# Quantised vision transformer layer with batch norm and routed experts

A Trainium2 kernel in raw Bass, and a series of changes to it. Each change is traced through the code, then its result is given.

The kernel embeds 16 images as 576 tokens in six tiles of 96, runs 12-head attention on rounded operands, applies a batch norm, and then a shared expert and routed experts with six choices per token. Each engine has its own hand-written stream, and semaphores such as `cT_ready`, `mean_done` and `sq_ready` carry every order between engines. TensorE results go through the eight banks of `ps`: the output projection uses banks 4 to 6, the batch sum over `r` bank 7 and the sum of squares bank 6. ScalarE and VectorE read the banks, round, and write the operands of the next product to SBUF. At several points `keep_busy` issues matmuls on the zeroed tile `idle`, whose results are not used, to keep TensorE active.

## The inputs

The reference program's inputs, by name, type and shape:

~~~text
x: float32 [16, 3, 96, 96]
L0_tok_conv_w: float32 [192, 3, 16, 16]
L0_tok_conv_b: float32 [192]
L0_tok_pos_table: float32 [1024, 192]
L0_attn_w_in: float32 [576, 192]
L0_attn_w_out: float32 [192, 192]
L0_ffn_Wg: float32 [128, 192]
L0_ffn_e_bias: float32 [128]
L0_ffn_W_gate_up: float32 [128, 192, 928]
L0_ffn_W_down: float32 [128, 464, 192]
L0_ffn_Wsg: float32 [192, 928]
L0_ffn_Wsu: float32 [192, 928]
L0_ffn_Wsd: float32 [928, 192]
~~~

## The kernel

This version passes the check below. Parts that the changes do not touch are left out, as marked.

~~~python
from contextlib import ExitStack
import numpy as np
import concourse.bass as bass
from concourse import mybir
F32 = mybir.dt.float32
BF16 = mybir.dt.bfloat16
I32 = mybir.dt.int32
U32 = mybir.dt.uint32
ALU = mybir.AluOpType
ACT = mybir.ActivationFunctionType
AX = mybir.AxisListType
RMAX = bass.bass_isa.ReduceOp.max
IMAGES, CHANNELS, SIDE, PATCH = 16, 3, 96, 16
GRID = SIDE // PATCH
SEQ = GRID * GRID
TOKENS = IMAGES * SEQ
PIXELS = CHANNELS * PATCH * PATCH
PIX_CHUNKS = PIXELS // 128
D = 192
HALF = D // 2
TABLE_SIDE = 32
BUSY_LOAD, BUSY_NORM, BUSY_BATCH, BUSY_MEAN, BUSY_NORM2, BUSY_ITEMS = 6, 16, 10, 4, 18, 3
TT = 96
NT = TOKENS // TT
HEADS, HD = 12, 16
HEADS_HALF = HEADS // 2
PAIRS = IMAGES // 2
DVE_PAIRS, POOL_PAIRS = 2, 3
BN_BY_DVE = 3
SLOT = 64
ROW = HEADS * SEQ
REP = 3
GROUPS = HEADS // REP
E, TOPK, CAP, INNER = 128, 6, 192, 464
WIDE = 2 * INNER
DOWN_FULL = 3
DOWN_REST = INNER - DOWN_FULL * 128
KEPT_MAX = TOKENS * TOPK
XROWS = KEPT_MAX + TT
XCOLS = D + 2
ITEMS_MAX = E + KEPT_MAX // (TT + 1)
PASSES_MAX = ITEMS_MAX // 2 + 1
STEPS, LAG = 2 * NT, 2
RANKS_STEP, TABLES_STEP = 2, 4
POOL_STEPS, POOL_AMID, DVE_FROM_TILE = 6, 2, 3
TABLE = ITEMS_MAX + 7
RING = 4
NOWHERE = 65536.0
TAKEN = -1e30
ROUTE_SCALE = 2.5
MAGIC = 12582912.0
QMAX = 127.0
TINY = 1e-8
EPS = 1e-5
C_IDENT = 0
C_BEFORE = 128
C_ONES = 256
C_POS = 384
C_COUNT = C_POS + TOKENS
C_HEADK = C_COUNT + TABLE
C_HEADV = C_HEADK + HEADS_HALF * SEQ
C_INDEX = C_HEADV + REP * SEQ
C_END = C_INDEX + 3
def constants():
    c = np.zeros((128, C_END), np.float32)
    c[:, C_IDENT:C_IDENT + 128] = np.eye(128)
    c[:, C_BEFORE:C_BEFORE + 128] = np.triu(np.ones((128, 128)), 1)
    c[:, C_ONES:C_ONES + 128] = 1
    for t in range(TOKENS):
        down, across = t % SEQ // GRID, t % GRID
        quarter = 2 * (down // (GRID // 2)) + across // (GRID // 2)
        c[SEQ // 4 * quarter + down % (GRID // 2) * (GRID // 2) + across % (GRID // 2), C_POS + t] = 1
    c[SEQ, C_POS:C_POS + TOKENS] = 1
    c[:, C_COUNT:C_COUNT + TABLE] = np.arange(TABLE)
    for p in range(HALF):
        h = p // HD
        c[p, C_HEADK + h * SEQ:C_HEADK + (h + 1) * SEQ] = 1
        c[p, C_HEADV + h % REP * SEQ:C_HEADV + (h % REP + 1) * SEQ] = 1
    c[:, C_INDEX] = np.arange(128)
    c[:, C_INDEX + 2] = np.arange(128) + TOKENS
    return c
def table_steps():
    edges = np.arange(1.0 / TABLE_SIDE, 1.0, 1.0 / TABLE_SIDE, dtype=np.float32)
    at = np.arange(0.0, 1.0 - 1e-6, 1.0 / GRID, dtype=np.float32)
    return [int(v) for v in np.searchsorted(edges, at, side="right")]
def vit_tower(nc, patches, conv_w, conv_b, pos_table, w_in, w_out, w_gate, e_bias,
              w_gate_up, w_down, ws_gate, ws_up, ws_down, consts, out):
    steps = table_steps()
    x_rows = nc.dram_tensor("x_rows", [XROWS, XCOLS], F32).ap()
    sums = [nc.dram_tensor(name, [TOKENS + TT, D], F32).ap() for name in ("sums_even", "sums_odd")]
    with ExitStack() as ctx:
        def sem(name):
            return ctx.enter_context(nc.semaphore(name))
        def keep(name, shape, dt=F32):
            return ctx.enter_context(nc.sbuf_tensor(name, shape, dt))
        cst = keep("cst", [128, C_END])
        ident = cst[:, C_IDENT:C_IDENT + 128]
        before = cst[:, C_BEFORE:C_BEFORE + 128]
        ones = cst[:, C_ONES:C_ONES + 128]
        count = cst[:, C_COUNT:C_COUNT + TABLE]
        ident_b = keep("ident_b", [128, 128], BF16)
        before_b = keep("before_b", [128, 128], BF16)
        ones_b = keep("ones_b", [128, 128], BF16)
        h = keep("h", [TT, NT, D])
        wg = keep("wg", [HALF, 2, E])
        bias = keep("bias", [TT, E])
        sh_gu = keep("sh_gu", [HALF, 2, 2, WIDE])
        sh_d = keep("sh_d", [128, 2, DOWN_FULL + 1, D])
        stat = keep("stat", [TT, NT, 6])
        mv = keep("mv", [TT, NT, 2])
        nrm = keep("nrm", [TT, 4, NT])
        zrow = keep("zrow", [TT, XCOLS])
        am = keep("am", [128, 12])
        gm = keep("gm", [128, 12])
        sc = keep("sc", [128, 40])
        magic = keep("magic", [128, 1])
        minus_magic = keep("minus_magic", [128, 1])
        spare = keep("spare", [1, 1])
        idle = keep("idle", [128, 512], BF16)
        ps = ctx.enter_context(nc.psum_tensor("ps", [128, 8, 512], F32))
        def bank_b(i, n):
            return ps[:, i, 0:n // 2].bitcast(BF16)
        with ExitStack() as part:
            def attn(name, shape, dt=F32):
                return part.enter_context(nc.sbuf_tensor(name, shape, dt))
            xp = attn("xp", [128, NT, PIX_CHUNKS, TT])
            cw = attn("cw", [128, PIX_CHUNKS, D])
            pos = attn("pos", [SEQ + 1, D])
            z = attn("z", [TT, NT, D])
            zT = attn("zT", [HALF, 2, TOKENS])
            wi = attn("wi", [HALF, 2, 3 * D])
            wi_q = attn("wi_q", [HALF, 2, 3 * D])
# ... lines 133 to 160 left out
        def moe(name, shape, dt=F32):
            return ctx.enter_context(nc.sbuf_tensor(name, shape, dt))
# ... lines 163 to 206 left out
        def col(i, p=128):
            return sc[0:p, i:i + 1]
# ... lines 209 to 241 left out
        def both(name):
            return [sem(name + "_even"), sem(name + "_odd")]
# ... lines 244 to 254 left out
        def half_rows(dram, a):
            rows = TOKENS // 2
            return dram[a * rows:(a + 1) * rows, :].rearrange("(t p) d -> p t d", p=TT)
        def half_tiles(a):
            return slice(a * NT // 2, (a + 1) * NT // 2)
        def shared_turned(n):
            return (4, innerT) if n == STEPS - 1 else (2, sh_iT)
        def product_ready(n):
            return (sh_in_ready[0], n + 1) if n < POOL_STEPS else (sh_in_ready[1], n - POOL_STEPS + 1)
# ... lines 264 to 267 left out
        def load_positions(engine, a):
            run = step * (quarter_side - 1) + 1
            table = pos_table.rearrange("(a r b c) d -> a b r c d", a=2, r=half_side, b=2)
            for b in range(2):
                first = quarter_side ** 2 * (2 * a + b)
                engine.dma_start(pos[first:first + quarter_side ** 2, :], table[a, b, 0:run:step, 0:run:step, :]).then_inc(ld_pos[a], 16)
        @block.sync
        def _(sp):
            sp.dma_start(cw[:], conv_w).then_inc(ld_conv, 16)
            for t in range(NT):
                sp.dma_start(xp[:, t, :, :], patches[:, t, :, :]).then_inc(ld_pix[t], 16)
            sp.dma_start(wi[:], w_in).then_inc(ld_wi, 16)
            sp.dma_start(wo[:], w_out).then_inc(ld_wo, 16)
            sp.dma_start(cst[:, 0:C_POS], consts[:, 0:C_POS]).then_inc(ld_const, 16)
            sp.dma_start(cst[:, C_COUNT:C_END], consts[:, C_COUNT:C_END]).then_inc(ld_const, 16)
            for i in range(2):
                part = slice(i * INNER, (i + 1) * INNER)
                sp.dma_start(sh_gu[:, i, :, 0:INNER], ws_gate[:, part].rearrange("(c p) n -> p c n", p=HALF)).then_inc(ld_shared, 16)
                sp.dma_start(sh_gu[:, i, :, INNER:WIDE], ws_up[:, part].rearrange("(c p) n -> p c n", p=HALF)).then_inc(ld_shared, 16)
                full = ws_down[i * INNER:i * INNER + DOWN_FULL * 128, :]
                sp.dma_start(sh_d[:, i, 0:DOWN_FULL, :], full.rearrange("(c p) n -> p c n", p=128)).then_inc(ld_shared, 16)
                sp.dma_start(sh_d[0:DOWN_REST, i, DOWN_FULL, :], ws_down[i * INNER + DOWN_FULL * 128:(i + 1) * INNER, :]).then_inc(ld_shared, 16)
            sp.wait_ge(tables_ready, 1)
            sp.wait_ge(rows_zeroed, 16)
            expert_pairs = sp.value_load(tab[0:1, 4, 1:2], min_val=1, max_val=E // 2)
            def load_expert(order, j):
                expert = sp.value_load(tab[0:1, 2, bass.ds(order, 1)], min_val=0, max_val=E - 1)
                free_at = sp.value_load(tab[0:1, 3, bass.ds(order, 1)], min_val=1, max_val=ITEMS_MAX + 2)
                sp.wait_ge(yy_done, free_at)
                sp.nop()
                slot = (order + 1) % RING
                sp.dma_start(r_gu[:, bass.ds(slot, 1), :].rearrange("p a (c n) -> p (a c) n", c=2),
                             w_gate_up[bass.ds(expert, 1)].rearrange("a (c p) n -> p (a c) n", p=HALF)).then_inc(gu_loaded[j], 16)
                sp.dma_start(r_d[:, bass.ds(slot, 1), 0:DOWN_FULL * D].rearrange("p a (c n) -> p (a c) n", n=D),
                             w_down[bass.ds(expert, 1), 0:DOWN_FULL * 128, :].rearrange("a (c p) n -> p (a c) n", p=128)).then_inc(d_loaded[j], 16)
                sp.dma_start(r_d[0:DOWN_REST, bass.ds(slot, 1), DOWN_FULL * D:(DOWN_FULL + 1) * D].rearrange("p a n -> p (a n)"),
                             w_down[bass.ds(expert, 1), DOWN_FULL * 128:INNER, :].rearrange("a p n -> p (a n)")).then_inc(rest_loaded[j], 16)
            def expert_landed(j, loads):
                for part in (d_loaded, rest_loaded, gu_loaded):
                    sp.wait_ge(part[j], 16 * loads)
                sp.sem_inc(weights_ready, 1)
            load_expert(0, 0)
            with sp.Fori(0, expert_pairs) as i:
                load_expert(2 * i + 1, 1)
                expert_landed(0, i + 1)
                load_expert(2 * i + 2, 0)
                expert_landed(1, i + 1)
            expert_landed(0, expert_pairs + 1)
            passes = sp.value_load(tab[0:1, 4, 2:3], min_val=1, max_val=PASSES_MAX)
            evens = sp.value_load(tab[0:1, 4, 3:4], min_val=1, max_val=ITEMS_MAX // 2 + 1)
            for j in range(2):
                sp.wait_ge(y_added[j], 16 * (evens, passes)[j] + 16)
                sp.nop()
                for a in range(2):
                    sp.dma_start(last[:, j, half_tiles(a), :], half_rows(sums[j], a)).then_inc(last_loaded[a][j], 16)
            sp.wait_ge(last_added, 1)
            sp.dma_start(half_rows(out, 0), last[:, 0, half_tiles(0), :]).then_inc(stored[0], 16)
            sp.wait_ge(x_loaded[1], 16 * passes + 16)
            sp.wait_ge(y_added[0], 16 * passes + 16)
            sp.sem_inc(all_landed, 1)
            for a in range(2):
                sp.wait_ge(stored[a], 16)
# ... lines 330 to 340 left out
            def all_max(first, width=1):
                n[0] += 1
                pool.wait_ge(amax, n[0])
                pool.partition_all_reduce(gm[:, first:first + width], am[:, first:first + width], 128, RMAX).then_inc(gmax, 1)
# ... lines 345 to 371 left out
            def shared_product(n):
                pool.wait_ge(sh_silu, n + 1)
                pool.wait_ge(sh_u_ready, n + 1)
                if n >= LAG:
                    pool.wait_ge(sh_T_done, n - LAG + 1)
                pool.tensor_tensor(sh_i[:, n % LAG, :], sh_g[:, n % LAG, :], sh_u[:, n % LAG, :], ALU.mult).then_inc(sh_in_ready[0], 1)
# ... lines 378 to 403 left out
        def _(act):
# ... lines 405 to 422 left out
            def out_of_psum(g):
                m, half = g // 2, g % 2
                act.wait_ge(proj_done, g + 1)
                act.activation(qkv[:, m, half * 288:(half + 1) * 288], ps[0:HALF, g % 8, 0:288], ACT.Copy).then_inc(proj_copied, 1)
# ... lines 427 to 436 left out
                act.wait_ge(s_done, p + 1)
                act.activation(s[:, p, :], ps[:, p, 0:ROW], ACT.Copy).then_inc(s_copied, 1)
            act.wait_ge(v_scaled, 1)
            act.activation(qkv[:, 4:6, :], qkv[:, 4:6, :], ACT.Identity, bias=magic[0:HALF, :], scale=col(V_I, HALF)).then_inc(v_shift, 1)
            act.wait_ge(v_shift, 1)
            for kc in range(2):
                act.activation(v_q[:, kc, :], qkv[:, 4 + kc, :], ACT.Identity, bias=minus_magic[0:HALF, :]).then_inc(v_rounded, 1)
            act.activation(spare[:], zrow[0:1, 0:1], ACT.Exp)
            act.wait_ge(scaled, 5)
            for p in range(DVE_PAIRS, PAIRS):
                act.activation(s[:, p, :], s[:, p, :], ACT.Identity, bias=magic[:, :], scale=col(S_I)).then_inc(s_shift, 1)
            for p in range(PAIRS):
                act.wait_ge(s_diff, p + 1)
                act.activation(s[:, p, :], s[:, p, :], ACT.Exp, scale=col(S_S)).then_inc(e_done, 1)
            for i in range(4):
                act.wait_ge(v_turned, i + 1)
                act.activation(v_blk[:, 4 * i:4 * i + 4, :], bank_b(4 + i, 4 * D)[0:REP * SEQ, :].rearrange("p (b c) -> p b c", b=4), ACT.Copy).then_inc(vblk_ready, 1)
            for p in range(PAIRS):
                act.wait_ge(aT_done, p + 1)
                act.activation(aT[:, p, :, :, 0:SEQ],
                               bank_b(p % 4, 512)[0:REP * SEQ, :].rearrange("p (g i q) -> p g i q", g=GROUPS, i=2)[:, :, :, 0:SEQ],
                               ACT.Copy).then_inc(aT_ready, 1)
            act.wait_ge(scaled, 3)
            act.activation(zq, z[:, :, :], ACT.Identity, bias=magic[0:TT, :], scale=col(Z_I, TT)).then_inc(z_shift, 1)
            act.wait_ge(scaled, 7)
            for p in range(0, PAIRS, 2):
                act.activation(c_t[:, p:p + 2, :], ps[:, 4 + p // 2, 0:2 * D].rearrange("p (a c) -> p a c", a=2),
                               ACT.Identity, bias=magic[:, :], scale=col(C_I)).then_inc(c_shift, 1)
            for p in range(PAIRS):
                act.wait_ge(cT_done, p + 1)
                act.activation(cT[:, :, 2 * p * SEQ:2 * (p + 1) * SEQ].rearrange("p c (i q) -> p c i q", i=2),
                               bank_b(p % 4, 256)[0:HALF, :].rearrange("p (c i q) -> p c i q", c=2, i=2)[:, :, :, 0:SEQ],
                               ACT.Copy).then_inc(cT_ready, 1)
            act.wait_ge(scaled, 8)
            for i in range(3):
                act.activation(y_t[:, 2 * i:2 * i + 2, :], ps[0:TT, 4 + i, 0:2 * D].rearrange("p (a c) -> p a c", a=2),
                               ACT.Identity, bias=magic[0:TT, :], scale=col(Y_I, TT)).then_inc(y_shift, 1)
            act.activation(spare[:], zrow[0:1, 0:1], ACT.Sqrt)
            for i in range(3):
                act.wait_ge(cen_ready, i + 1)
                act.activation(sq[:, i, :, :], cen[:, 2 * i:2 * i + 2, :], ACT.Square).then_inc(sq_ready, 1)
            act.wait_ge(var_ready, 2)
            act.activation(bn[:, 1, :], bn[:, 0, :], ACT.Sqrt).then_inc(std_ready, 1)
            act.wait_ge(scaled, 9)
            later = slice(BN_BY_DVE, NT)
            act.activation(cen[:, later, :], cen[:, later, :], ACT.Identity, bias=magic[0:TT, :], scale=col(R_I, TT)).then_inc(bn_rounded, 1)
            act.wait_ge(bn_rounded, 1)
            act.activation(cen[:, later, :], cen[:, later, :], ACT.Identity, bias=minus_magic[0:TT, :]).then_inc(bn_rounded, 1)
            act.wait_ge(var_ready, 3)
            act.activation(nrm[:, 1, :], nrm[:, 0, :], ACT.Sqrt).then_inc(std_ready, 1)
            for g in range(4):
                half, kc = g // 2, g % 2
                act.wait_ge(z2T_done, g + 1)
                act.activation(z2T[:, kc, half * 288:(half + 1) * 288], ps[0:HALF, g, 0:288], ACT.Copy).then_inc(z2T_ready, 1)
            for i in range(2):
                n = 4 if i == 0 else 2
                act.wait_ge(logits_done, i + 1)
                act.activation(sig[:, 4 * i:4 * i + n, :], ps[0:TT, 4 + i, 0:n * E].rearrange("p (a c) -> p a c", a=n), ACT.Sigmoid).then_inc(sig_ready, 1)
            for n in range(STEPS + LAG):
                m = n - LAG
                if n == STEPS - 1:
                    act.wait_ge(tables_ready, 1)
                    passes = act.value_load(tab[0:1, 4, 2:3], min_val=1, max_val=PASSES_MAX)
                    second_row = act.value_load(tab[0:1, 1, 1:2], min_val=0, max_val=KEPT_MAX)
                if n < STEPS:
                    act.wait_ge(sh_gu_done, 2 * n + 1)
                    if m >= 0:
                        act.wait_ge(*product_ready(m))
                    act.activation(sh_g[:, n % LAG, :], ps[0:TT, 0, 0:INNER], ACT.Silu).then_inc(sh_silu, 1)
                if m >= 0:
                    act.wait_ge(sh_T_done, m + 1)
                    bank, rows_T = shared_turned(m)
                    if 1 <= m < STEPS - 1:
                        act.wait_ge(sh_y_done, m)
                    act.activation(rows_T[:, 0:DOWN_FULL, :], ps[:, bank, 0:DOWN_FULL * TT].rearrange("p (a c) -> p a c", c=TT), ACT.Copy).then_inc(sh_T_ready, 1)
                    act.activation(rows_T[0:DOWN_REST, DOWN_FULL, :], ps[0:DOWN_REST, bank, DOWN_FULL * TT:(DOWN_FULL + 1) * TT], ACT.Copy).then_inc(sh_T_ready, 1)
                if n < STEPS:
                    act.wait_ge(sh_gu_done, 2 * n + 2)
                    act.activation(sh_u[:, n % LAG, :], ps[0:TT, 1, 0:INNER], ACT.Copy).then_inc(sh_u_ready, 1)
                if n < TOPK // 2:
                    for k in (2 * n, 2 * n + 1):
                        act.activation(pairs[:, :, k, 0:D], z2[:, :, :], ACT.Copy).then_inc(zcopy_ready, 1)
                if n == STEPS + LAG - 1:
                    act.wait_ge(scattered, 16 * NT * TOPK)
                    act.dma_start(xt[:, 0, :], x_rows[0:TT, :]).then_inc(first_x, 16)
                if m >= 0 and m % 2:
                    act.wait_ge(sh_y_done, m + 1)
                    act.activation(sh_y[:, m // 2, :], ps[0:TT, 3, 0:D], ACT.Copy).then_inc(sh_y_ready, 1)
            act.dma_start(xt[:, 1, :], x_rows[bass.ds(second_row, TT), :]).then_inc(x_loaded[1], 16)
            act.wait_ge(first_xT, 1)
            act.activation(xT[:, :, :], ps[0:HALF, 4, 0:2 * TT].rearrange("p (a c) -> p a c", a=2), ACT.Copy).then_inc(xT_ready[0], 1)
            act.sem_inc(silu_ready[1], 1)
            act.wait_ge(sums_ready, 1)
            act.dma_start(sums[0][0:TOKENS, :].rearrange("(t p) d -> p t d", p=TT), sh_y[:, :, :]).then_inc(sums_stored, 16)
            with act.Fori(0, passes) as i:
                now = act.snap(i + 1)
                for j in range(2):
                    next_row = act.value_load(tab[0:1, 1, bass.ds(2 * i + (j + 2), 1)], min_val=0, max_val=KEPT_MAX)
                    act.wait_ge(g_done[j], now)
                    act.wait_ge(inner_ready[1 - j], now)
                    act.activation(silu_g[:], ps[0:TT, 0, 0:INNER], ACT.Silu).then_inc(silu_ready[j], 1)
                    act.wait_ge(noted[j], now)
                    act.nop()
                    act.dma_start(xt[:, j, :], x_rows[bass.ds(next_row, TT), :]).then_inc(x_loaded[j], 16)
                    act.wait_ge(xT_done[1 - j], now)
                    act.activation(xT[:, :, :], ps[0:HALF, 4, 0:2 * TT].rearrange("p (a c) -> p a c", a=2), ACT.Copy).then_inc(xT_ready[1 - j], 1)
            act.wait_ge(last_added, 2)
            act.dma_start(half_rows(out, 1), last[:, 0, half_tiles(1), :]).then_inc(stored[1], 16)
        @block.tensor
        def _(pe):
            def keep_busy(times, bank=7):
                for _ in range(times):
                    pe.matmul(ps[:, bank, :], idle[:, 0:128], idle[:, :], start=True, stop=True)
            pe.wait_ge(idle_ready, 1)
            keep_busy(BUSY_LOAD)
            pe.sem_inc(yy_done, 1)
            pe.wait_ge(ld_conv, 16)
            for t in range(NT):
                pe.wait_ge(ld_pix[t], 16)
                dst = ps[0:TT, t // 2, (t % 2) * D:(t % 2 + 1) * D]
                for c in range(PIX_CHUNKS):
                    pe.matmul(dst, xp[:, t, c, :], cw[:, c, :], start=(c == 0), stop=False)
                if t == 0:
                    pe.wait_ge(ld_pos[0], 16 * 3)
                    pe.wait_ge(ld_pos[1], 16 * 3)
                mm = pe.matmul(dst, cst[0:SEQ + 1, C_POS + t * TT:C_POS + (t + 1) * TT], pos[:, :], start=False, stop=True)
                if t % 2:
                    mm.then_inc(conv_done, 1)
            def turned(src, first_bank, ready, done):
                for g in range(4):
                    half, kc = g // 2, g % 2
                    pe.wait_ge(ready, 3 * half + 3)
                    for j in range(3):
                        mm = pe.transpose(ps[0:HALF, first_bank + g, j * TT:(j + 1) * TT],
                                          src[:, 3 * half + j, kc * HALF:(kc + 1) * HALF], ident[0:TT, 0:TT])
                    mm.then_inc(done, 1)
            pe.wait_ge(ld_const, 32)
            keep_busy(BUSY_NORM)
            turned(z, 3, z_ready, zT_done)
            pe.wait_ge(wi_ready, 1)
            pe.wait_ge(zT_ready, 4)
            for g in range(12):
                m, half = g // 2, g % 2
                if g >= 8:
                    pe.wait_ge(proj_copied, g - 7)
                for kc in range(2):
                    mm = pe.matmul(ps[0:HALF, g % 8, 0:288], wi_q[:, kc, m * HALF:(m + 1) * HALF],
                                   zT[:, kc, half * 288:(half + 1) * 288], start=(kc == 0), stop=(kc == 1))
                mm.then_inc(proj_done, 1)
            pe.wait_ge(proj_copied, 12)
            for c in range(2):
                pe.wait_ge(q_ready, c + 1)
                pe.wait_ge(kblk_ready, c + 1)
                for p in range(PAIRS):
                    for b in range(2):
                        mm = pe.matmul(ps[b * SLOT:(b + 1) * SLOT, p, c * 216:(c + 1) * 216],
                                       q_q[:, c, 2 * p + b, :], k_blk[:, c, 2 * p + b, :], start=True, stop=True)
                    if c == 1:
                        mm.then_inc(s_done, 1)
            pe.wait_ge(s_copied, PAIRS)
            pe.wait_ge(consts_b, 4)
            for img in range(IMAGES):
                for kc in range(2):
                    pe.wait_ge(vrep_ready, 2)
                    at = img % 4 * D + kc * HALF
                    mm = pe.transpose(bank_b(4 + img // 4, 4 * D)[0:REP * SEQ, at:at + HALF], v_rep[:, kc, img, :], ident_b[0:HALF, 0:HALF])
                if img % 4 == 3:
                    mm.then_inc(v_turned, 1)
            pe.wait_ge(vblk_ready, 4)
            for p in range(PAIRS + 1):
                if p < PAIRS:
                    pe.wait_ge(a_ready, p + 1)
                    if p >= 4:
                        pe.wait_ge(aT_ready, p - 3)
                    for g in range(GROUPS):
                        mm = pe.transpose(bank_b(p % 4, 512)[0:REP * SEQ, g * 128:(g + 1) * 128],
                                          a_q[:, p, g * REP * SEQ:(g + 1) * REP * SEQ], ident_b[:, :])
                    mm.then_inc(aT_done, 1)
                if p >= 1:
                    q = p - 1
                    pe.wait_ge(aT_ready, q + 1)
                    for b in range(2):
                        for g in range(GROUPS):
                            at = (q % 2) * D + g * REP * HD
                            mm = pe.matmul(ps[b * SLOT:(b + 1) * SLOT, 4 + q // 2, at:at + REP * HD],
                                           aT[:, q, g, b, :], v_blk[:, 2 * q + b, g * REP * HD:(g + 1) * REP * HD],
                                           start=True, stop=True)
                    mm.then_inc(c_done, 1)
            pe.wait_ge(aT_ready, PAIRS)
            for p in range(PAIRS):
                pe.wait_ge(c_ready, p // 2 + 1)
                if p >= 4:
                    pe.wait_ge(cT_ready, p - 3)
                for kc in range(2):
                    mm = pe.transpose(bank_b(p % 4, 256)[0:HALF, kc * 128:(kc + 1) * 128],
                                      c_q[:, p, kc * HALF:(kc + 1) * HALF], ident_b[:, :])
                mm.then_inc(cT_done, 1)
            pe.wait_ge(cT_ready, PAIRS)
            pe.wait_ge(wo_ready, 1)
            for t in range(NT):
                for kc in range(2):
                    mm = pe.matmul(ps[0:TT, 4 + t // 2, (t % 2) * D:(t % 2 + 1) * D], cT[:, kc, t * TT:(t + 1) * TT],
                                   wo_q[:, kc, :], start=(kc == 0), stop=(kc == 1))
                if t % 2:
                    mm.then_inc(y_done, 1)
            keep_busy(BUSY_BATCH)
            for t in range(NT):
                pe.wait_ge(r_ready, t // 2 + 1)
                mm = pe.matmul(ps[0:TT, 7, 0:D], ones[0:TT, 0:TT], r[:, t, :], start=(t == 0), stop=(t == NT - 1))
            mm.then_inc(mean_done, 1)
            keep_busy(BUSY_MEAN, 3)
            for t in range(NT):
                pe.wait_ge(sq_ready, t // 2 + 1)
                mm = pe.matmul(ps[0:TT, 6, 0:D], ones[0:TT, 0:TT], sq[:, t // 2, t % 2, :], start=(t == 0), stop=(t == NT - 1))
            mm.then_inc(sq_done, 1)
            pe.wait_ge(scaled, 9)
            keep_busy(BUSY_NORM2)
            turned(z2, 0, z2_ready, z2T_done)
            pe.wait_ge(z2T_ready, 4)
            pe.wait_ge(ld_wg, 32)
            for t in range(NT):
                for kc in range(2):
                    mm = pe.matmul(ps[0:TT, 4 + t // 4, (t % 4) * E:(t % 4 + 1) * E], z2T[:, kc, t * TT:(t + 1) * TT],
                                   wg[:, kc, :], start=(kc == 0), stop=(kc == 1))
                if t in (3, NT - 1):
                    mm.then_inc(logits_done, 1)
            def shared_gate_up(n, up):
                t, half = n // 2, n % 2
                if n >= 1:
                    pe.wait_ge((sh_silu, sh_u_ready)[up], n)
                for kc in range(2):
                    mm = pe.matmul(ps[0:TT, up, 0:INNER], z2T[:, kc, t * TT:(t + 1) * TT],
                                   sh_gu[:, half, kc, up * INNER:(up + 1) * INNER], start=(kc == 0), stop=(kc == 1))
                mm.then_inc(sh_gu_done, 1)
            def shared_turn(n):
                pe.wait_ge(*product_ready(n))
                bank = shared_turned(n)[0]
                for c in range(DOWN_FULL + 1):
                    rows = 128 if c < DOWN_FULL else DOWN_REST
                    mm = pe.transpose(ps[0:rows, bank, c * TT:(c + 1) * TT], sh_i[:, n % LAG, c * 128:c * 128 + rows], ident[0:TT, 0:TT])
                mm.then_inc(sh_T_done, 1)
            def shared_down(n):
                t, half = n // 2, n % 2
                pe.wait_ge(sh_T_ready, 2 * n + 2)
                if half == 0 and t >= 1:
                    pe.wait_ge(sh_y_ready, t)
                for c in range(DOWN_FULL + 1):
                    rows = 128 if c < DOWN_FULL else DOWN_REST
                    mm = pe.matmul(ps[0:TT, 3, 0:D], shared_turned(n)[1][0:rows, c, :], sh_d[0:rows, half, c, :],
                                   start=(half == 0 and c == 0), stop=(half == 1 and c == DOWN_FULL))
                mm.then_inc(sh_y_done, 1)
            def ranks():
                for t in range(NT):
                    pe.wait_ge(mask_ready, t + 1)
                    for j in range(t):
                        pe.matmul(ps[0:TT, 6 + t // 4, (t % 4) * E:(t % 4 + 1) * E], ones_b[0:TT, 0:TT], mask[:, j, :], start=(j == 0), stop=False)
                    pe.matmul(ps[0:TT, 6 + t // 4, (t % 4) * E:(t % 4 + 1) * E], before_b[0:TT, 0:TT], mask[:, t, :], start=(t == 0), stop=True)
                pe.wait_ge(sig_ready, 2)
                for t in range(NT):
                    mm = pe.matmul(ps[:, 5, 0:1], mask[:, t, :], ones_b[0:TT, 0:1], start=(t == 0), stop=(t == NT - 1))
                mm.then_inc(rank_done, 1)
            def bases():
                pe.wait_ge(kept_ready, 1)
                pe.matmul(ps[0:TT, 5, 128:256], kept_b[:, :], before_b[:, :], start=True, stop=True)
                pe.matmul(ps[:, 5, 256:260], before_b[:, :], ecol_b[:, :], start=True, stop=True).then_inc(base_done, 1)
            def tables():
                pe.wait_ge(hot_ready, 1)
                for dst, value in ((ps[0:1, 4, 0:TABLE], 0), (ps[0:1, 5, 0:TABLE], 1)):
                    for second in range(2):
                        pe.matmul(dst, ecol[:, 8 + 4 * second + value:9 + 4 * second + value], oh[:, second, :],
                                  start=(second == 0), stop=(second == 1))
                pe.matmul(ps[0:1, 5, 256:256 + TABLE], ecol[:, 10:11], oh[:, 2, :], start=True, stop=True)
                pe.matmul(ps[0:1, 4, 256:256 + TABLE], ecol[:, 11:12], oh[:, 3, :], start=True, stop=True)
                pe.matmul(ps[0:1, 6, 0:2], ones[:, 0:1], ecol[:, 4:6], start=True, stop=True)
                pe.matmul(ps[0:TT, 7, 0:TABLE], lim_col[:, 0, :], oh[:, 0, :], start=True, stop=False)
                pe.matmul(ps[0:TT, 7, 0:TABLE], lim_col[:, 1, :], oh[:, 1, :], start=False, stop=True).then_inc(table_done, 1)
            pe.wait_ge(ld_shared, 16 * 8)
            for n in range(STEPS + LAG):
                if n < STEPS:
                    shared_gate_up(n, 0)
                if n == RANKS_STEP + 1:
                    bases()
                if LAG <= n < STEPS + LAG - 1:
                    shared_turn(n - LAG)
                if n < STEPS:
                    shared_gate_up(n, 1)
                if n == STEPS + LAG - 2:
                    pe.wait_ge(tables_ready, 1)
                    shared_turn(STEPS - 1)
                if n >= LAG:
                    shared_down(n - LAG)
                if n == RANKS_STEP:
                    ranks()
                if n == TABLES_STEP:
                    tables()
            def turn_x(j, done):
                for kc in range(2):
                    mm = pe.transpose(ps[0:HALF, 4, kc * TT:(kc + 1) * TT], xt[:, j, kc * HALF:(kc + 1) * HALF], ident[0:TT, 0:TT])
                mm.then_inc(done, 1)
            pe.wait_ge(tables_ready, 1)
            passes = pe.value_load(tab[0:1, 4, 2:3], min_val=1, max_val=PASSES_MAX)
            pe.wait_ge(first_x, 16)
            turn_x(0, first_xT)
            pe.wait_ge(sh_T_ready, 2 * STEPS)
            pe.wait_ge(sh_y_ready, NT)
            pe.wait_ge(bank_zeroed, 1)
            keep_busy(BUSY_ITEMS)
            with pe.Fori(0, passes) as i:
                now = pe.snap(i + 1)
                x_now = pe.snap(16 * now)
                order = [None, None]
                for j in range(2):
                    q = 1 - j
                    order[j] = pe.value_load(tab[0:1, 0, bass.ds(2 * i + j, 1)], min_val=0, max_val=E)
                    gu = r_gu[:, bass.ds(order[j] % RING, 1), :].rearrange("p a n -> p (a n)")
                    pe.wait_ge(weights_ready, order[j])
                    pe.wait_ge(xT_ready[j], now)
                    pe.wait_ge(silu_ready[q], now)
                    for kc in range(2):
                        mm = pe.matmul(ps[0:TT, 0, 0:INNER], xT[:, kc, :], gu[:, kc * WIDE:kc * WIDE + INNER], start=(kc == 0), stop=(kc == 1))
                    mm.then_inc(g_done[j], 1)
# ... lines 758 to 780 left out
        def _(dve):
            chain = [0]
            def link(ins):
                chain[0] += 1
                ins.then_inc(dve_chain, 1)
                dve.wait_ge(dve_chain, chain[0])
            scales = [0]
            def scale(first, unit, size, inverse, n):
                scales[0] += 1
                dve.wait_ge(gmax, n)
                if unit is None:
                    link(dve.tensor_scalar(col(T0), gm[:, first:first + 1], TINY, None, ALU.max))
                else:
                    link(dve.tensor_scalar(col(T0), gm[:, first:first + 1], col(unit), TINY, ALU.mult, ALU.max))
                link(dve.tensor_scalar(col(size), col(T0), 1.0 / QMAX, None, ALU.mult))
                link(dve.reciprocal(col(inverse), col(size)))
                if unit is not None:
                    link(dve.tensor_tensor(col(inverse), col(inverse), col(unit), ALU.mult))
            def root(var, std, t1, t2, n):
                dve.wait_ge(std_ready, n)
                link(dve.reciprocal(t1, std))
                link(dve.scalar_tensor_tensor(t2, t1, -0.5, var, ALU.mult, ALU.mult))
                link(dve.tensor_tensor(t2, t2, t1, ALU.mult))
                link(dve.scalar_tensor_tensor(t2, t2, 1.5, t1, ALU.add, ALU.mult))
            dve.memset(idle[:], 0.0).then_inc(idle_ready, 1)
            dve.wait_ge(zeroed, 6)
            dve.wait_ge(ld_wi, 16)
            dve.tensor_reduce(am[0:HALF, 0:1], wi[:], AX.XY, ALU.max, apply_absolute_value=True).then_inc(amax, 1)
            dve.wait_ge(ld_wo, 16)
            dve.tensor_reduce(am[0:HALF, 1:2], wo[:], AX.XY, ALU.max, apply_absolute_value=True).then_inc(amax, 1)
            scale(0, None, WI_S, WI_I, 1)
            dve.sem_inc(scaled, 1)
# ... lines 813 to 838 left out
            dve.wait_ge(z_ready, NT)
            dve.tensor_reduce(am[0:TT, 2:3], z[:], AX.XY, ALU.max, apply_absolute_value=True).then_inc(amax, 1)
            scale(2, None, Z_S, Z_I, 3)
            dve.sem_inc(scaled, 1)
            def largest(g):
                dve.wait_ge(proj_copied, g + 1)
                dve.tensor_reduce(row[0:HALF, 3, g:g + 1], qkv[:, g // 2, (g % 2) * 288:(g % 2 + 1) * 288], AX.X, ALU.max, apply_absolute_value=True).then_inc(proj_max, 1)
            for g in range(8):
                largest(g)
# ... lines 848 to 870 left out
            for p in range(PAIRS):
# ... lines 872 to 874 left out
                dve.wait_ge(s_copied, p + 1)
                dve.tensor_reduce(row[:, 1, p:p + 1], s[:, p, :], AX.X, ALU.max, apply_absolute_value=True).then_inc(s_max, 1)
            dve.wait_ge(s_max, PAIRS)
            dve.tensor_reduce(am[:, 6:7], row[:, 1, 0:PAIRS], AX.X, ALU.max).then_inc(amax, 1)
            def row_max(p):
                return dve.tensor_reduce(row[:, 0, p * HEADS:(p + 1) * HEADS], s[:, p, :].rearrange("p (h k) -> p h k", h=HEADS), AX.X, ALU.max)
# ... lines 881 to 921 left out
            for p in range(0, PAIRS, 2):
                dve.wait_ge(c_done, p + 2)
                ins = dve.tensor_reduce(row[:, 0, p // 2:p // 2 + 1], ps[:, 4 + p // 2, 0:2 * D], AX.X, ALU.max, apply_absolute_value=True)
            link(ins)
            dve.tensor_reduce(am[:, 8:9], row[:, 0, 0:4], AX.X, ALU.max).then_inc(amax, 1)
# ... lines 927 to 934 left out
            for i in range(3):
                dve.wait_ge(y_done, i + 1)
                ins = dve.tensor_reduce(row[0:TT, 1, i:i + 1], ps[0:TT, 4 + i, 0:2 * D], AX.X, ALU.max, apply_absolute_value=True)
            link(ins)
            dve.tensor_reduce(am[0:TT, 9:10], row[0:TT, 1, 0:3], AX.X, ALU.max).then_inc(amax, 1)
# ... lines 940 to 953 left out
            dve.wait_ge(cen_ready, 3)
            link(dve.tensor_reduce(peak[:, 0, :], cen.rearrange("p t d -> p d t"), AX.X, ALU.max, apply_absolute_value=True))
            dve.wait_ge(sq_done, 1)
            dve.tensor_scalar(bn[:, 0, :], ps[0:TT, 6, 0:D], 1.0 / TOKENS, EPS, ALU.mult, ALU.add).then_inc(var_ready, 1)
# ... lines 958 to 970 left out
            def shared_product(n):
                dve.wait_ge(sh_silu, n + 1)
                dve.wait_ge(sh_u_ready, n + 1)
                dve.wait_ge(sh_T_done, n - LAG + 1)
                dve.tensor_tensor(sh_i[:, n % LAG, :], sh_g[:, n % LAG, :], sh_u[:, n % LAG, :], ALU.mult).then_inc(sh_in_ready[1], 1)
# ... lines 976 to 999 left out
            def chosen(slot, values, into):
                for k in range(TOPK):
                    ins = dve.scalar_tensor_tensor(pick[:, slot, k, :], count[0:TT, 0:E], topf[:, t, k:k + 1], values[:, t, :],
                                                   ALU.is_equal, ALU.mult, accum_out=into[:, t, k:k + 1])
                return ins
# ... lines 1005 to 1126 left out
_NAMES = ["patches", "conv_w", "conv_b", "pos_table", "w_in", "w_out", "w_gate", "e_bias",
          "w_gate_up", "w_down", "ws_gate", "ws_up", "ws_down", "consts"]
def kernel(x, L0_tok_conv_w, L0_tok_conv_b, L0_tok_pos_table, L0_attn_w_in, L0_attn_w_out, L0_ffn_Wg,
# ... lines 1130 to 1132 left out
    def halves(w):
        return np.ascontiguousarray(np.asarray(w).T.reshape(2, HALF, -1).transpose(1, 0, 2))
# ... lines 1135 to 1146 left out
    for name, a in zip(_NAMES, values):
        arrays[f"in_{name}"] = np.ascontiguousarray(a)
        args.append(nc.dram_tensor(f"in_{name}", a.shape, mybir.dt.from_np(a.dtype), kind="ExternalInput").ap())
    out = nc.dram_tensor("out_h", (IMAGES, SEQ, D), F32, kind="ExternalOutput").ap()
# ... lines 1151 to 1154 left out
~~~

## The check

Each version is built for the chip and then run in the instruction-level simulator with its race detector on. The run must end, and the outputs must be finite and agree with the reference within bounds. A version can fail by a data race (a PSUM bank conflict among them), a semaphore race, a deadlock, NaN or inf, wrong values, a read of memory that it has not written, or a refusal by the build. The simulator fills memory that was never written with NaN and refuses most reads of bytes that still belong to an earlier tile.

## Change 1, to the kernel above

~~~diff
--- before.py
+++ after.py
@@ -19,7 +19,7 @@
 D = 192
 HALF = D // 2
 TABLE_SIDE = 32
-BUSY_LOAD, BUSY_NORM, BUSY_BATCH, BUSY_MEAN, BUSY_NORM2, BUSY_ITEMS = 6, 16, 10, 4, 18, 3
+BUSY_LOAD, BUSY_NORM, BUSY_BATCH, BUSY_NORM2, BUSY_ITEMS = 6, 16, 10, 18, 3
 TT = 96
 NT = TOKENS // TT
 HEADS, HD = 12, 16
@@ -544,9 +544,9 @@
             act.dma_start(half_rows(out, 1), last[:, 0, half_tiles(1), :]).then_inc(stored[1], 16)
         @block.tensor
         def _(pe):
-            def keep_busy(times, bank=7):
+            def keep_busy(times):
                 for _ in range(times):
-                    pe.matmul(ps[:, bank, :], idle[:, 0:128], idle[:, :], start=True, stop=True)
+                    pe.matmul(ps[:, 7, :], idle[:, 0:128], idle[:, :], start=True, stop=True)
             pe.wait_ge(idle_ready, 1)
             keep_busy(BUSY_LOAD)
             pe.sem_inc(yy_done, 1)
@@ -644,7 +644,6 @@
                 pe.wait_ge(r_ready, t // 2 + 1)
                 mm = pe.matmul(ps[0:TT, 7, 0:D], ones[0:TT, 0:TT], r[:, t, :], start=(t == 0), stop=(t == NT - 1))
             mm.then_inc(mean_done, 1)
-            keep_busy(BUSY_MEAN, 3)
             for t in range(NT):
                 pe.wait_ge(sq_ready, t // 2 + 1)
                 mm = pe.matmul(ps[0:TT, 6, 0:D], ones[0:TT, 0:TT], sq[:, t // 2, t % 2, :], start=(t == 0), stop=(t == NT - 1))
~~~

The change removes `BUSY_MEAN` and the filler matmuls into bank 3 after `mean_done`, and fixes the bank of `keep_busy` at 7. Two things are to be checked: whether every remaining `keep_busy` call writes bank 7 only when no value there is still needed, and whether the matmuls into `ps[0:TT, 6, 0:D]` are held by semaphores alone until `sq` is written and bank 6 is free.

The five calls left never passed a `bank`, so each still writes `ps[:, 7, :]`; only bank 3 loses writes, and those carry no `then_inc`. `BUSY_LOAD` precedes every PSUM value. `BUSY_NORM` stands between the convolution in banks 0 to 2 and `turned(z, 3, z_ready, zT_done)` in banks 3 to 6. Ahead of `BUSY_BATCH`, ScalarE, a strict FIFO, reads bank 7 into `c_t`, behind `scaled` 7 and so behind VectorE's maximum over that bank, before its `cT` copies, which `pe.wait_ge(cT_ready, PAIRS)` awaits. `BUSY_NORM2` follows `sq_ready` 3, squares of the rows centred with the sum, and `pe.wait_ge(scaled, 9)`. `BUSY_ITEMS` follows `pe.wait_ge(tables_ready, 1)`. Bank 7 is spent each time.

`pe.wait_ge(sq_ready, t // 2 + 1)` asks for 1, 1, 2, 2, 3, 3 against three increments, one per `Square`. Bank 6 held projection tiles 4 and 5. VectorE's maximum over it feeds the scale behind `act.wait_ge(scaled, 8)`, and ScalarE's `y_t` read precedes the squares on its queue. `sq_ready` 1 therefore means that bank 6 is free, without any filler's duration.

Verdict: it passes the check.

Result: the version passed the check.

## Change 2, on top of change 1

~~~diff
--- before.py
+++ after.py
@@ -19,7 +19,7 @@
 D = 192
 HALF = D // 2
 TABLE_SIDE = 32
-BUSY_LOAD, BUSY_NORM, BUSY_BATCH, BUSY_NORM2, BUSY_ITEMS = 6, 16, 10, 18, 3
+BUSY_LOAD, BUSY_NORM, BUSY_BATCH, BUSY_MEAN, BUSY_NORM2, BUSY_ITEMS = 6, 16, 10, 3, 18, 3
 TT = 96
 NT = TOKENS // TT
 HEADS, HD = 12, 16
@@ -644,6 +644,7 @@
                 pe.wait_ge(r_ready, t // 2 + 1)
                 mm = pe.matmul(ps[0:TT, 7, 0:D], ones[0:TT, 0:TT], r[:, t, :], start=(t == 0), stop=(t == NT - 1))
             mm.then_inc(mean_done, 1)
+            keep_busy(BUSY_MEAN)
             for t in range(NT):
                 pe.wait_ge(sq_ready, t // 2 + 1)
                 mm = pe.matmul(ps[0:TT, 6, 0:D], ones[0:TT, 0:TT], sq[:, t // 2, t % 2, :], start=(t == 0), stop=(t == NT - 1))
~~~

The change restores `BUSY_MEAN` with the value 3 and issues that many `keep_busy` matmuls between the increment of `mean_done` and the matmuls over `sq`. Two things are to be checked: whether the sum in `ps[0:TT, 7, 0:D]` has been read by its consumers before the filler writes bank 7, and whether the matmuls into `ps[0:TT, 6, 0:D]` still follow `sq_ready`.

Six matmuls over `r` build the sum in `ps[0:TT, 7, 0:D]`, and completion of the sixth raises `mean_done`, so a reader can start only then. GpSimd and DMA cannot reach PSUM, and ScalarE's stream goes from the `y_t` reads of banks 4 to 6 to `act.wait_ge(cen_ready, i + 1)`, which leaves VectorE as the reader. On TensorE the next line is `keep_busy(BUSY_MEAN)`: three matmuls into `ps[:, 7, :]` with no wait ahead of them. The first wait after `mean_done` is the one on `sq_ready`, and it stands behind them.

VectorE's read of partitions 0 to 95 is thus unordered against three writes of the whole bank. The Trainium skill's page "PSUM — Partial Sum Buffer" calls two engines at once in one bank and quadrant a collision, with wrong data for the reader. Since `idle` is zero, a read that comes late finds zeros.

The matmuls into bank 6 do wait for `sq_ready`, 1 to 3 against three increments, but this comes after the damage. The data race is on bank 7.

Verdict: it fails with a data race.

Result: the version failed with a data race.

~~~text
PsumBankConflict: PSUM bank conflict (core 0): DVE READ(ps) and the earlier PE WRITE(ps) both use PSUM bank 7, partitions 0-31, and nothing orders them: the earlier instruction is PE instruction #307 and engine DVE is only synchronized with PE instructions through #304. Two engines may not access one 2048-byte PSUM bank within the same 32-partition quadrant at the same time, reads included and whether or not their bytes overlap (here partitions 0-127 on PE and 0-95 on DVE): the bank is one single-ported RAM per partition and the hardware does not arbitrate. On trn2 the NEFF runs to completion and NRT reports TRAINIUM_NC_ERROR_TYPE_PSUM_COLLISION (NRT_EXEC_COMPLETED_WITH_ERR, code 1004), a colliding read can return corrupted data and a colliding Activation or DVE write is mostly dropped; measured for every pairing of a PE write, an Activation read or write and a DVE read or write in one block, clean across quadrants and across banks. Order the two with a semaphore wait, or put them on different banks. (neuron-cc's scheduler fences such pairs, in a pass concourse does not run; Tile serializes the accesses to each PSUM bank.)
[cut]
~~~

## Change 3, to the kernel above

~~~diff
--- before.py
+++ after.py
@@ -644,7 +644,6 @@
                 pe.wait_ge(r_ready, t // 2 + 1)
                 mm = pe.matmul(ps[0:TT, 7, 0:D], ones[0:TT, 0:TT], r[:, t, :], start=(t == 0), stop=(t == NT - 1))
             mm.then_inc(mean_done, 1)
-            keep_busy(BUSY_MEAN, 3)
             for t in range(NT):
                 pe.wait_ge(sq_ready, t // 2 + 1)
                 mm = pe.matmul(ps[0:TT, 6, 0:D], ones[0:TT, 0:TT], sq[:, t // 2, t % 2, :], start=(t == 0), stop=(t == NT - 1))
~~~

The change deletes the call `keep_busy(BUSY_MEAN, 3)` after `mean_done` and leaves the constant and the `bank` parameter in place. Two things are to be checked: whether the matmuls into `ps[0:TT, 6, 0:D]` wait on semaphores for `sq` and for the earlier readers of bank 6, and whether the later `turned(z2, 0, z2_ready, z2T_done)` needs nothing that the filler left in bank 3.

After `mean_done` TensorE now meets `pe.wait_ge(sq_ready, t // 2 + 1)` directly. ScalarE raises `sq_ready` once after each of three `Square` activations, and the waits ask for 1, 1, 2, 2, 3, 3, so each slice of `sq` is written before its matmul. Bank 6 held projection tiles 4 and 5. VectorE's maximum over them passes `link(ins)` into `am[0:TT, 9:10]`, which feeds the scale that ScalarE awaits with `act.wait_ge(scaled, 8)`. ScalarE's own read into `y_t` stands before the squares on a strict FIFO queue. `sq_ready` 1 therefore covers both readers, and the filler carried no increment that any wait counts.

`turned(z2, 0, z2_ready, z2T_done)` writes three 96-column transposes into each of banks 0 to 3, and ScalarE reads exactly `ps[0:HALF, g, 0:288]`. Every column read is freshly written. Bank 3 then keeps its last context transposes, those for `p` = 7, until that moment, as banks 0 to 2 keep theirs, and `pe.wait_ge(cT_ready, PAIRS)` has shown them all copied. The zeros of the filler were no operand of anything.

Verdict: it passes the check.

Result: the version passed the check.
